# A change to a kernel

A Trainium2 kernel in raw Bass. Each change is traced through the code before it is run; then its result is given, and at the end why.

## The inputs

The reference program's inputs, by name, type and shape:

~~~text
x: float32 [8, 128, 512]
itok_B_6_15: int32 [8]
itok_B_3_7: int32 [8]
itok_B_1_14: int32 [8]
condB_coeff: float32 [8]
mask_Bx4096x4096_ik1: int32 [8, 512, 512]
L0_cond_base_weight: float32 [512, 512]
L0_cond_base_bias: float32 [512]
L0_cond_lora_A_w: float32 [32, 16, 512]
L0_cond_lora_B_w: float32 [32, 512, 16]
L1_cond_weight: float32 [8, 512, 512]
L2_cond_weight: float32 [16, 512, 512]
L3_cond_W: float32 [512, 512]
L3_cond_b: float32 [512]
~~~

## The kernel

This version passes the check below. Lines that stand in the diff are not repeated here, as marked.

~~~python
from contextlib import ExitStack
import concourse.bass as bass
from concourse import mybir
ALU = mybir.AluOpType
ACT = mybir.ActivationFunctionType
F32 = mybir.dt.float32
F32R = mybir.dt.float32r
I32 = mybir.dt.int32
P = 128
Q = 32
def adapter_chain(nc, x, ids_lora, ids_w1, ids_w2, coeff, mask, base_w, base_b, lora_a, lora_b, w1, w2, w3, b3, out):
    NB, S, D = x.shape
    C = D // P
    R = lora_a.shape[1]
    KB = D // Q
    assert S == P and D == P * C and 2 * R == Q and R * C <= P
    ctx = ExitStack()
    with ctx:
        def sb(name, shape, dt=F32):
            return ctx.enter_context(nc.sbuf_tensor(name, shape, dt))
        def ps(name, shape):
            return ctx.enter_context(nc.psum_tensor(name, shape, F32))
        def sem(name):
            return ctx.enter_context(nc.semaphore(name))
        ident = sb("ident", [P, P])
        ids = sb("ids", [1, 3 * NB], I32)
        coeff_all = sb("coeff_all", [P, NB])
        bias_rows = sb("bias_rows", [2, D])
        bias_hi = sb("bias_hi", [2, D], F32R)
        bias_lo = sb("bias_lo", [2, D], F32R)
        ones2 = sb("ones2", [2, P], F32R)
        bias3 = sb("bias3", [2, D], F32R)
        base_raw = sb("base_raw", [P, C, D])
        w3_raw = sb("w3_raw", [P, C, D])
        base_hi = sb("base_hi", [P, C, D], F32R)
        base_lo = sb("base_lo", [P, C, D], F32R)
        w3_hi = sb("w3_hi", [P, C, D], F32R)
        w3_lo = sb("w3_lo", [P, C, D], F32R)
        w1_raw = sb("w1_raw", [P, KB, P])
        w2_raw = sb("w2_raw", [P, KB, P])
        w1_t = sb("w1_t", [P, C, D])
        w2_t = sb("w2_t", [P, C, D])
        w1_hi = sb("w1_hi", [P, C, D], F32R)
        w1_lo = sb("w1_lo", [P, C, D], F32R)
        w2_hi = sb("w2_hi", [P, C, D], F32R)
        w2_lo = sb("w2_lo", [P, C, D], F32R)
        mask_raw = sb("mask_raw", [P, C * D], I32)
        sign = sb("sign", [P, C, D], F32R)
        a_raw = sb("a_raw", [R, D])
        lora_at = sb("lora_at", [P, C, 3, 2 * R], F32R)
        b_raw = sb("b_raw", [3 * Q, KB, R])
        b_t = sb("b_t", [3 * Q, D])
        h_stack = sb("h_stack", [P, S], F32R)
        b_stack = sb("b_stack", [P, D], F32R)
        x_n = [sb(f"x{l}_n", [P, D]) for l in range(4)]
        x_hi = [sb(f"x{l}_hi", [P, C, S], F32R) for l in range(4)]
        x_lo = [sb(f"x{l}_lo", [P, C, S], F32R) for l in range(4)]
        diff = sb("diff", [P, D])
        y_n = sb("y_n", [P, D])
        ps_31 = ps("ps_31", [P, D])
        ps_sign = ps("ps_sign", [P, D])
        ps_20 = ps("ps_20", [P, D])
        ps_xt = [ps(f"ps_xt{k}", [P, C, S]) for k in range(2)]
        ps_lora = ps("ps_lora", [P, 512])
        ps_wt = [ps(f"ps_wt{k}", [P, C, P]) for k in range(2)]
        ps_h = ps_lora[0:3 * 2 * R, 0:S]
        ps_at = ps_lora[:, S:S + C * R].rearrange("p (c r) -> p c r", c=C)
        ids_ld = sem("ids_ld")
        coeff_ld = sem("coeff_ld")
        bias_ld = sem("bias_ld")
        bias_put = [sem(f"bias_put{k}") for k in range(2)]
        base_ld = [sem(f"base_ld{k}") for k in range(C)]
        w3_ld = sem("w3_ld")
        x_ld = sem("x_ld")
        a_ld = sem("a_ld")
        b_ld = sem("b_ld")
        w1_ld = sem("w1_ld")
        w2_ld = sem("w2_ld")
        mask_ld = sem("mask_ld")
        y_st = sem("y_st")
        ident_zero = sem("ident_zero")
        ident_ok = sem("ident_ok")
# ... lines 83 to 92 stand in the diff
        x_ok = [None] + [sem(f"x{l}_ok") for l in range(1, 4)]
        mm = [sem(f"mm{l}") for l in range(4)]
        mm_sign = sem("mm_sign")
        a_tp = sem("a_tp")
        a_hi_ok = sem("a_hi_ok")
        a_lo_ok = sem("a_lo_ok")
        h_mm = sem("h_mm")
        h_hi_ok = sem("h_hi_ok")
        h_lo_ok = sem("h_lo_ok")
        b_tp = sem("b_tp")
        b_hi_ok = sem("b_hi_ok")
        b_lo_ok = sem("b_lo_ok")
        w1_tp = sem("w1_tp")
        w2_tp = sem("w2_tp")
        w1_hi_ok = sem("w1_hi_ok")
        w2_hi_ok = sem("w2_hi_ok")
        w1_lo_ok = sem("w1_lo_ok")
        w2_lo_ok = sem("w2_lo_ok")
# ... lines 111 to 167 stand in the diff
            for k, v in enumerate((base_b, b3)):
                pool.dma_start(bias_rows[k:k + 1], v.rearrange("(a b) -> a b", a=1)).then_inc(bias_ld, 16)
            nc.gpsimd.memset(ident[:], 0.0).then_inc(ident_zero, 1)
            pool.wait_ge(ident_zero, 1)
            nc.gpsimd.affine_select(out=ident[:], in_=ident[:], compare_op=ALU.not_equal, fill=1.0, base=0,
                                    pattern=[[-1, P]], channel_multiplier=1).then_inc(ident_ok, 1)
            pool.wait_ge(ident_ok, 1)
            nc.gpsimd.memset(ones2[:].bitcast(F32), 1.0).then_inc(ones_ok, 1)
            pool.wait_ge(ones_ok, 1)
# ... lines 177 to 423 stand in the diff
def kernel(**inputs):
    import numpy as _np
    import concourse.bacc as _bacc
    from concourse import mybir as _mybir
    from concourse.bass_utils import run_bass_kernel_spmd as _run
    nc = _bacc.Bacc("TRN2", target_bir_lowering=False, num_devices=1)
    arrays, args = {}, []
    for name in _INS:
        a = _np.ascontiguousarray(inputs[name])
        arrays[f"in_{name}_dram"] = a
        args.append(nc.dram_tensor(f"in_{name}_dram", a.shape, _mybir.dt.from_np(a.dtype), kind="ExternalInput").ap())
    shape = inputs['x'].shape
    args.append(nc.dram_tensor("out_0_dram", shape, _mybir.dt.from_np(_np.dtype('float32')), kind="ExternalOutput").ap())
    adapter_chain(nc, *args)
    r = _run(nc, [arrays], core_ids=[0])
    return r.results[0]["out_0_dram"]
~~~

## The check

Each version is built for the chip and then run in the instruction-level simulator with its race detector on. The run must end, and the outputs must be finite and agree with the reference within bounds. A version can fail by a data race, a semaphore race, a deadlock, NaN or inf, wrong values, a read of memory that it has not written, or a refusal by the build. The simulator fills memory that was never written with NaN and refuses most reads of bytes that still belong to an earlier tile.

## Change 1, to the kernel above

~~~diff
--- before.py
+++ after.py
@@ -83,10 +83,11 @@
         ones_ok = sem("ones_ok")
         bias_hi_ok = sem("bias_hi_ok")
         bias_lo_ok = sem("bias_lo_ok")
-        diag_ok = sem("diag_ok")
-        shared_tp = sem("shared_tp")
-        shared_hi = sem("shared_hi")
-        shared_lo = sem("shared_lo")
+        base_diag_ok = sem("base_diag_ok")
+        w3_diag_ok = sem("w3_diag_ok")
+        unit_tp = sem("unit_tp")
+        unit_hi = sem("unit_hi")
+        unit_lo = sem("unit_lo")
         x_tp = [sem(f"x{l}_tp") for l in range(4)]
         x_hi_ok = [sem(f"x{l}_hi_ok") for l in range(4)]
         x_lo_ok = [sem(f"x{l}_lo_ok") for l in range(4)]
@@ -111,57 +112,80 @@
         sign_ok = sem("sign_ok")
         diff_ok = sem("diff_ok")
         y_ok = sem("y_ok")
-        LAST = NB + 3
         LOOP = (4, NB)
-        def run_steps(eng, step):
-            for t in range(LOOP[0]):
-                step(t, [0 <= t - l < NB for l in range(4)])
-            with eng.Fori(*LOOP) as t:
-                step(t, [True] * 4)
-            for t in range(LOOP[1], LAST):
-                step(t, [0 <= t - l < NB for l in range(4)])
-        def after(eng, s, n):
+        BASE, W1, W2, W3 = range(0, 4 * C, C)
+        WARM_UP = 8
+        def before(eng, s, n):
             if not isinstance(n, int) or n > 0:
                 eng.wait_ge(s, n)
+        def spare(l, b):
+            return 3 - l if isinstance(b, int) and (l, b) in ((0, 1), (3, NB - 1)) else l
         halves = [(h * C // 2, (h + 1) * C // 2) for h in range(2)]
-        WARM_UP = 8
+        unit_bank = [ps_wt[0][:], ps_wt[1][:], ps_sign[:].rearrange("p (c o) -> p c o", c=C)]
         block = ctx.enter_context(nc.Block())
         @block.sync
         def _(sp):
-            sp.dma_start(x_n[0][:], x[0]).then_inc(x_ld, 16)
+            def index(k, b, count):
+                return sp.value_load(ids[0:1, bass.ds(b + k * NB, 1)], min_val=0, max_val=count - 1)
+            def load_x(b):
+                before(sp, x_tp[0], b)
+                sp.dma_start(x_n[0][:], x[bass.ds(b, 1)].rearrange("a s d -> (a s) d")).then_inc(x_ld, 16)
+            def load_lora(b):
+                i = index(0, b, lora_a.shape[0])
+                before(sp, a_tp, b)
+                sp.dma_start(a_raw[:], lora_a[bass.ds(i, 1)].rearrange("a r d -> (a r) d")).then_inc(a_ld, 16)
+                before(sp, b_tp, b)
+                for q in range(3):
+                    sp.dma_start(b_raw[q * Q:(q + 1) * Q],
+                                 lora_b[bass.ds(i, 1)].rearrange("a (p k) r -> (a p) k r", k=KB)).then_inc(b_ld, 16)
+            def load_first(dst, weights, k, s):
+                i = index(k, 0, weights.shape[0])
+                sp.dma_start(dst[:].rearrange("p k j -> p (k j)").rearrange("p (n i) -> p n i", i=D),
+                             weights[bass.ds(i, 1)].rearrange("a (n p) i -> (a p) n i", p=P)).then_inc(s, 16)
+            def load_adapter(dst, weights, k, b, tp, s):
+                i = index(k, b, weights.shape[0])
+                if isinstance(b, int) and b == 1:
+                    sp.wait_ge(unit_tp, (W1, W2)[k - 1] + C)
+                else:
+                    sp.wait_ge(tp, (b - 1) * C)
+                for q in range(P // Q):
+                    src = weights[bass.ds(i, 1), :, q * P:(q + 1) * P]
+                    sp.dma_start(dst[q * Q:(q + 1) * Q], src.rearrange("a (k r) i -> (a r) k i", r=Q)).then_inc(s, 16)
+            def load_mask(b):
+                before(sp, sign_ok, b)
+                sp.dma_start(mask_raw[:], mask[bass.ds(b, 1)].rearrange("a (p c) o -> (a p) (c o)", c=C)).then_inc(mask_ld, 16)
+            def store_y(b):
+                sp.wait_ge(y_ok, b + 1)
+                sp.dma_start(out[bass.ds(b, 1)].rearrange("a s d -> (a s) d"), y_n[:]).then_inc(y_st, 16)
+            def step(t):
+                load_x(t)
+                load_lora(t)
+                load_adapter(w1_raw, w1, 1, t, w1_tp, w1_ld)
+                load_adapter(w2_raw, w2, 2, t, w2_tp, w2_ld)
+                if not isinstance(t, int) or t >= 3:
+                    store_y(t - 3)
+                load_mask(t - 1)
+            load_x(0)
             for k in range(C):
                 sp.dma_start(base_raw[:, k, :], base_w[k * P:(k + 1) * P, :]).then_inc(base_ld[k], 16)
             sp.wait_ge(ids_ld, 3 * 16)
-            def load_adapter(dst, weights, k, t, s):
-                i = sp.value_load(ids[0:1, bass.ds(t + k * NB, 1)], min_val=0, max_val=weights.shape[0] - 1)
-                for q in range(P // Q):
-                    src = weights[bass.ds(i, 1), :, q * P:(q + 1) * P]
-                    sp.dma_start(dst[q * Q:(q + 1) * Q], src.rearrange("a (k r) i -> (a r) k i", r=Q)).then_inc(s, 16)
-            def step(t, on):
-                if on[0]:
-                    if not isinstance(t, int) or t > 0:
-                        sp.wait_ge(x_tp[0], t)
-                        sp.dma_start(x_n[0][:], x[bass.ds(t, 1)].rearrange("a s d -> (a s) d")).then_inc(x_ld, 16)
-                    i = sp.value_load(ids[0:1, bass.ds(t, 1)], min_val=0, max_val=lora_a.shape[0] - 1)
-                    after(sp, a_tp, t)
-                    sp.dma_start(a_raw[:], lora_a[bass.ds(i, 1)].rearrange("a r d -> (a r) d")).then_inc(a_ld, 16)
-                    after(sp, b_tp, t)
-                    for q in range(3):
-                        sp.dma_start(b_raw[q * Q:(q + 1) * Q],
-                                     lora_b[bass.ds(i, 1)].rearrange("a (p k) r -> (a p) k r", k=KB)).then_inc(b_ld, 16)
-                    after(sp, w1_tp, t * C)
-                    load_adapter(w1_raw, w1, 1, t, w1_ld)
-                    after(sp, w2_tp, t * C)
-                    load_adapter(w2_raw, w2, 2, t, w2_ld)
-                    if isinstance(t, int) and t == 0:
-                        sp.dma_start(w3_raw[:], w3.rearrange("(k p) i -> p k i", p=P)).then_inc(w3_ld, 16)
-                if on[3]:
-                    sp.wait_ge(y_ok, t - 2)
-                    sp.dma_start(out[bass.ds(t - 3, 1)].rearrange("a s d -> (a s) d"), y_n[:]).then_inc(y_st, 16)
-                if on[1]:
-                    after(sp, sign_ok, t - 1)
-                    sp.dma_start(mask_raw[:], mask[bass.ds(t - 1, 1)].rearrange("a (p c) o -> (a p) (c o)", c=C)).then_inc(mask_ld, 16)
-            run_steps(sp, step)
+            load_lora(0)
+            load_first(w1_raw, w1, 1, w1_ld)
+            load_x(1)
+            load_lora(1)
+            load_first(w2_raw, w2, 2, w2_ld)
+            load_adapter(w1_raw, w1, 1, 1, w1_tp, w1_ld)
+            load_mask(0)
+            sp.dma_start(w3_raw[:], w3.rearrange("(k p) i -> p k i", p=P)).then_inc(w3_ld, 16)
+            load_adapter(w2_raw, w2, 2, 1, w2_tp, w2_ld)
+            step(2)
+            step(3)
+            with sp.Fori(*LOOP) as t:
+                step(t)
+            store_y(NB - 3)
+            load_mask(NB - 1)
+            store_y(NB - 2)
+            store_y(NB - 1)
             sp.wait_ge(y_st, 16 * NB)
         @block.gpsimd
         def _(pool):
@@ -177,247 +201,395 @@
             nc.gpsimd.memset(h_stack[3 * Q:P].bitcast(F32), 1.0).then_inc(ones_ok, 1)
             pool.wait_ge(ones_ok, 2)
             pool.dma_start(coeff_all[:], coeff.rearrange("(a b) -> a b", a=1).broadcast_to([P, NB])).then_inc(coeff_ld, 16)
+            def add_diag(raw, k, ok):
+                v = raw[:, k, k * P:(k + 1) * P]
+                nc.gpsimd.tensor_tensor(v, v, ident[:], ALU.add).then_inc(ok, 1)
+                pool.wait_ge(ok, k + 1)
+            def w1_rest(b, parts):
+                for h in parts:
+                    a, e = halves[h]
+                    pool.wait_ge(w1_hi_ok, 2 * (b - 1) + h + 1)
+                    nc.gpsimd.tensor_tensor(w1_lo[:, a:e], w1_t[:, a:e], w1_hi[:, a:e].bitcast(F32),
+                                            ALU.subtract).then_inc(w1_lo_ok, 1)
+            for k in range(C):
+                pool.wait_ge(base_ld[k], 16)
+                add_diag(base_raw, k, base_diag_ok)
             pool.wait_ge(bias_lo_ok, 1)
             for k, rows in enumerate((b_stack[3 * Q:3 * Q + 2], bias3[:])):
                 for n, part in enumerate((bias_hi, bias_lo)):
                     pool.dma_start(rows[n:n + 1].bitcast(F32), part[k:k + 1].bitcast(F32)).then_inc(bias_put[k], 16)
-            def step(t, on):
-                if on[0]:
-                    for h, (a, b) in enumerate(halves):
-                        pool.wait_ge(w1_hi_ok, 2 * t + h + 1)
-                        nc.gpsimd.tensor_tensor(w1_lo[:, a:b], w1_t[:, a:b], w1_hi[:, a:b].bitcast(F32),
-                                                ALU.subtract).then_inc(w1_lo_ok, 1)
-            run_steps(pool, step)
+            pool.wait_ge(w3_ld, 16)
+            for k in range(C):
+                add_diag(w3_raw, k, w3_diag_ok)
+            w1_rest(1, [0])
+            w1_rest(2, [0, 1])
+            w1_rest(3, [0, 1])
+            with pool.Fori(*LOOP) as t:
+                w1_rest(t, [0, 1])
         @block.scalar
         def _(act):
             for k, v in enumerate((ids_lora, ids_w1, ids_w2)):
                 act.dma_start(ids[:, k * NB:(k + 1) * NB], v.rearrange("(a b) -> a b", a=1)).then_inc(ids_ld, 16)
-            def shared_round(dst, n):
+            def units_round(dst, n):
                 for k in range(C):
-                    act.wait_ge(shared_tp, n + k + 1)
-                    nc.scalar.activation(dst[:, :, k * P:(k + 1) * P], ps_wt[k % 2][:], ACT.Copy).then_inc(shared_hi, 1)
+                    act.wait_ge(unit_tp, n + k + 1)
+                    nc.scalar.activation(dst[:, :, k * P:(k + 1) * P], unit_bank[(n + k) % 3],
+                                         ACT.Copy).then_inc(unit_hi, 1)
             def x_round(l, b):
                 act.wait_ge(x_tp[l], b + 1)
-                after(act, mm[l], b)
-                nc.scalar.activation(x_hi[l][:], ps_xt[1 - l % 2][:], ACT.Copy).then_inc(x_hi_ok[l], 1)
+                if spare(l, b) == l:
+                    before(act, mm[l], b)
+                nc.scalar.activation(x_hi[spare(l, b)][:], ps_xt[1 - l % 2][:], ACT.Copy).then_inc(x_hi_ok[l], 1)
             def w_round(dst, src, b, tp, used, ok):
                 for h, (a, e) in enumerate(halves):
-                    act.wait_ge(tp, C * b + e)
+                    act.wait_ge(tp, C * (b - 1) + e)
                     if h == 0:
-                        after(act, used, b)
+                        act.wait_ge(used, b)
                     nc.scalar.activation(dst[:, a:e], src[:, a:e], ACT.Copy).then_inc(ok, 1)
+            def w1_round(b):
+                w_round(w1_hi, w1_t, b, w1_tp, mm[1], w1_hi_ok)
+            def w2_round(b):
+                w_round(w2_hi, w2_t, b, w2_tp, mm[2], w2_hi_ok)
+            def a_round(b):
+                act.wait_ge(a_tp, b + 1)
+                before(act, h_mm, b)
+                nc.scalar.activation(lora_at[:, :, :, 0:R], ps_at.unsqueeze(2).broadcast_to([P, C, 3, R]),
+                                     ACT.Copy).then_inc(a_hi_ok, 1)
+            def b_round(b):
+                act.wait_ge(b_tp, b + 1)
+                before(act, mm[0], b)
+                nc.scalar.activation(b_stack[0:3 * Q], b_t[:], ACT.Copy).then_inc(b_hi_ok, 1)
+            def h_round(b):
+                act.wait_ge(h_mm, b + 1)
+                nc.scalar.activation(h_stack[0:3 * Q], ps_h, ACT.Copy).then_inc(h_hi_ok, 1)
+            def x1_out(b):
+                act.wait_ge(mm[0], b + 1)
+                before(act, x_ok[2], b)
+                nc.scalar.activation(x_n[1][:], ps_20[:], ACT.Copy).then_inc(x_ok[1], 1)
+            def signs(b):
+                act.wait_ge(mask_ld, 16 * (b + 1))
+                before(act, mm_sign, b)
+                nc.scalar.activation(sign[:].rearrange("p c o -> p (c o)"), mask_raw[:], ACT.Copy,
+                                     scale=2.0, bias=-1.0).then_inc(sign_ok, 1)
+            def scale_diff(b):
+                act.wait_ge(mm_sign, b + 1)
+                before(act, y_ok, b)
+                nc.scalar.activation(diff[:], ps_sign[:], ACT.Copy,
+                                     scale=coeff_all[:, bass.ds(b, 1)]).then_inc(diff_ok, 1)
+            def step(t):
+                x_round(1, t - 1)
+                scale_diff(t - 3)
+                signs(t - 2)
+                x_round(0, t)
+                a_round(t)
+                w2_round(t - 1)
+                x_round(3, t - 2)
+                b_round(t)
+                h_round(t)
+                w1_round(t)
+                x1_out(t)
+                x_round(2, t - 1)
             act.wait_ge(bias_ld, 2 * 16)
             nc.scalar.activation(bias_hi[:], bias_rows[:], ACT.Copy).then_inc(bias_hi_ok, 1)
             x_round(0, 0)
-            shared_round(base_hi, 0)
+            units_round(base_hi, BASE)
+            a_round(0)
+            x_round(0, 1)
+            b_round(0)
+            h_round(0)
+            x1_out(0)
+            a_round(1)
+            b_round(1)
+            units_round(w1_hi, W1)
+            h_round(1)
+            x_round(1, 0)
+            units_round(w2_hi, W2)
+            x1_out(1)
+            x_round(2, 0)
+            x_round(1, 1)
+            w1_round(1)
+            x_round(0, 2)
+            a_round(2)
+            signs(0)
+            units_round(w3_hi, W3)
+            w2_round(1)
+            x_round(3, 0)
+            b_round(2)
+            h_round(2)
+            w1_round(2)
+            x1_out(2)
+            x_round(2, 1)
             act.wait_ge(coeff_ld, 16)
-            def step(t, on):
-                if on[1]:
-                    x_round(1, t - 1)
-                if on[3]:
-                    act.wait_ge(mm_sign, t - 2)
-                    after(act, y_ok, t - 3)
-                    nc.scalar.activation(diff[:], ps_sign[:], ACT.Copy,
-                                         scale=coeff_all[:, bass.ds(t - 3, 1)]).then_inc(diff_ok, 1)
-                if on[2]:
-                    act.wait_ge(mask_ld, 16 * (t - 1))
-                    after(act, mm_sign, t - 2)
-                    nc.scalar.activation(sign[:].rearrange("p c o -> p (c o)"), mask_raw[:], ACT.Copy,
-                                         scale=2.0, bias=-1.0).then_inc(sign_ok, 1)
-                if on[0]:
-                    if not isinstance(t, int) or t > 0:
-                        x_round(0, t)
-                    act.wait_ge(a_tp, t + 1)
-                    after(act, h_mm, t)
-                    nc.scalar.activation(lora_at[:, :, :, 0:R], ps_at.unsqueeze(2).broadcast_to([P, C, 3, R]),
-                                         ACT.Copy).then_inc(a_hi_ok, 1)
-                if on[1]:
-                    w_round(w2_hi, w2_t, t - 1, w2_tp, mm[2], w2_hi_ok)
-                if on[2]:
-                    x_round(3, t - 2)
-                if on[0]:
-                    act.wait_ge(b_tp, t + 1)
-                    after(act, mm[0], t)
-                    nc.scalar.activation(b_stack[0:3 * Q], b_t[:], ACT.Copy).then_inc(b_hi_ok, 1)
-                    act.wait_ge(h_mm, t + 1)
-                    nc.scalar.activation(h_stack[0:3 * Q], ps_h, ACT.Copy).then_inc(h_hi_ok, 1)
-                    w_round(w1_hi, w1_t, t, w1_tp, mm[1], w1_hi_ok)
-                    act.wait_ge(mm[0], t + 1)
-                    after(act, x_ok[2], t)
-                    nc.scalar.activation(x_n[1][:], ps_20[:], ACT.Copy).then_inc(x_ok[1], 1)
-                if on[1]:
-                    x_round(2, t - 1)
-                if isinstance(t, int) and t == 1:
-                    shared_round(w3_hi, C)
-            run_steps(act, step)
+            step(3)
+            with act.Fori(*LOOP) as t:
+                step(t)
+            x_round(1, NB - 1)
+            scale_diff(NB - 3)
+            signs(NB - 2)
+            w2_round(NB - 1)
+            x_round(3, NB - 2)
+            x_round(2, NB - 1)
+            scale_diff(NB - 2)
+            signs(NB - 1)
+            x_round(3, NB - 1)
+            scale_diff(NB - 1)
         @block.vector
         def _(dve):
-            def shared_diag(raw, k, n):
-                v = raw[:, k, k * P:(k + 1) * P]
-                nc.vector.tensor_tensor(v, v, ident[:], ALU.add).then_inc(diag_ok, 1)
-            def shared_rest(lo, hi, n):
+            def units_rest(lo, hi, n):
                 for k in range(C):
-                    dve.wait_ge(shared_hi, n + k + 1)
-                    nc.vector.tensor_tensor(lo[:, :, k * P:(k + 1) * P], ps_wt[k % 2][:],
-                                            hi[:, :, k * P:(k + 1) * P].bitcast(F32), ALU.subtract).then_inc(shared_lo, 1)
+                    dve.wait_ge(unit_hi, n + k + 1)
+                    nc.vector.tensor_tensor(lo[:, :, k * P:(k + 1) * P], unit_bank[(n + k) % 3],
+                                            hi[:, :, k * P:(k + 1) * P].bitcast(F32), ALU.subtract).then_inc(unit_lo, 1)
             def x_rest(l, b):
                 dve.wait_ge(x_hi_ok[l], b + 1)
-                nc.vector.tensor_tensor(x_lo[l][:], ps_xt[1 - l % 2][:], x_hi[l][:].bitcast(F32),
+                nc.vector.tensor_tensor(x_lo[spare(l, b)][:], ps_xt[1 - l % 2][:], x_hi[spare(l, b)][:].bitcast(F32),
                                         ALU.subtract).then_inc(x_lo_ok[l], 1)
             def w_turn(dst, raw, b, ld, used, tp):
-                dve.wait_ge(ld, 16 * (P // Q) * (b + 1))
-                after(dve, used, 2 * b)
+                dve.wait_ge(ld, 16 + 16 * (P // Q) * b)
+                before(dve, used, 2 * (b - 1))
                 for c in range(C):
                     nc.vector.transpose(dst[:, c, :].rearrange("p (k j) -> p k j", j=Q),
                                         raw[:].rearrange("p k (j c) -> p c k j", c=C)[:, c]).then_inc(tp, 1)
-            dve.wait_ge(ident_ok, 1)
-            for k in range(C):
-                dve.wait_ge(base_ld[k], 16)
-                shared_diag(base_raw, k, 0)
-                if k == 0:
-                    dve.wait_ge(bias_hi_ok, 1)
-                    nc.vector.tensor_tensor(bias_lo[:], bias_rows[:], bias_hi[:].bitcast(F32), ALU.subtract).then_inc(bias_lo_ok, 1)
-                    x_rest(0, 0)
-            shared_rest(base_lo, base_hi, 0)
-            def step(t, on):
-                if on[1]:
-                    w_turn(w2_t, w2_raw, t - 1, w2_ld, w2_lo_ok, w2_tp)
-                    x_rest(1, t - 1)
-                if on[0]:
-                    dve.wait_ge(b_ld, 3 * 16 * (t + 1))
-                    after(dve, b_lo_ok, t)
-                    nc.vector.transpose(b_t[:].rearrange("q (p k) -> q k p", k=KB),
-                                        b_raw[:].unsqueeze(2).broadcast_to([3 * Q, KB, 2, R])).then_inc(b_tp, 1)
-                if on[3]:
-                    dve.wait_ge(diff_ok, t - 2)
-                    dve.wait_ge(mm[3], t - 2)
-                    after(dve, y_st, 16 * (t - 3))
-                    nc.vector.tensor_tensor(y_n[:], ps_31[:], diff[:], ALU.add).then_inc(y_ok, 1)
-                if on[2]:
-                    dve.wait_ge(mm[2], t - 1)
-                    nc.vector.tensor_tensor(x_n[3][:], ps_20[:], x_n[2][:], ALU.add).then_inc(x_ok[3], 1)
-                if on[0]:
-                    if not isinstance(t, int) or t > 0:
-                        x_rest(0, t)
-                    dve.wait_ge(a_hi_ok, t + 1)
-                    nc.vector.tensor_tensor(lora_at[:, :, :, R:2 * R], ps_at.unsqueeze(2).broadcast_to([P, C, 3, R]),
-                                            lora_at[:, :, :, 0:R].bitcast(F32), ALU.subtract).then_inc(a_lo_ok, 1)
-                    w_turn(w1_t, w1_raw, t, w1_ld, w1_lo_ok, w1_tp)
-                if on[1]:
-                    if on[2]:
-                        dve.wait_ge(x_ok[3], t - 1)
-                    dve.wait_ge(mm[1], t)
-                    nc.vector.tensor_tensor(x_n[2][:], ps_31[:], x_n[1][:], ALU.add).then_inc(x_ok[2], 1)
-                if on[2]:
-                    x_rest(3, t - 2)
-                if on[0]:
-                    dve.wait_ge(b_hi_ok, t + 1)
-                    nc.vector.tensor_tensor(b_stack[2 * Q:3 * Q], b_t[2 * Q:3 * Q], b_stack[2 * Q:3 * Q].bitcast(F32),
-                                            ALU.subtract).then_inc(b_lo_ok, 1)
-                    dve.wait_ge(h_hi_ok, t + 1)
-                    nc.vector.tensor_tensor(h_stack[Q:2 * Q], ps_h[Q:2 * Q], h_stack[Q:2 * Q].bitcast(F32),
-                                            ALU.subtract).then_inc(h_lo_ok, 1)
-                if on[1]:
-                    for h, (a, e) in enumerate(halves):
-                        dve.wait_ge(w2_hi_ok, 2 * (t - 1) + h + 1)
-                        nc.vector.tensor_tensor(w2_lo[:, a:e], w2_t[:, a:e], w2_hi[:, a:e].bitcast(F32),
-                                                ALU.subtract).then_inc(w2_lo_ok, 1)
-                    x_rest(2, t - 1)
-                if isinstance(t, int) and t == 1:
-                    dve.wait_ge(w3_ld, 16)
-                    for k in range(C):
-                        shared_diag(w3_raw, k, C)
-                    shared_rest(w3_lo, w3_hi, C)
-            run_steps(dve, step)
+            def w1_turn(b):
+                w_turn(w1_t, w1_raw, b, w1_ld, w1_lo_ok, w1_tp)
+            def w2_turn(b):
+                w_turn(w2_t, w2_raw, b, w2_ld, w2_lo_ok, w2_tp)
+            def w_rest(lo, t_, hi, b, hi_ok, lo_ok, parts):
+                for h in parts:
+                    a, e = halves[h]
+                    dve.wait_ge(hi_ok, 2 * (b - 1) + h + 1)
+                    nc.vector.tensor_tensor(lo[:, a:e], t_[:, a:e], hi[:, a:e].bitcast(F32), ALU.subtract).then_inc(lo_ok, 1)
+            def w2_rest(b):
+                w_rest(w2_lo, w2_t, w2_hi, b, w2_hi_ok, w2_lo_ok, [0, 1])
+            def a_rest(b):
+                dve.wait_ge(a_hi_ok, b + 1)
+                nc.vector.tensor_tensor(lora_at[:, :, :, R:2 * R], ps_at.unsqueeze(2).broadcast_to([P, C, 3, R]),
+                                        lora_at[:, :, :, 0:R].bitcast(F32), ALU.subtract).then_inc(a_lo_ok, 1)
+            def b_turn(b):
+                dve.wait_ge(b_ld, 3 * 16 * (b + 1))
+                before(dve, b_lo_ok, b)
+                nc.vector.transpose(b_t[:].rearrange("q (p k) -> q k p", k=KB),
+                                    b_raw[:].unsqueeze(2).broadcast_to([3 * Q, KB, 2, R])).then_inc(b_tp, 1)
+            def b_rest(b):
+                dve.wait_ge(b_hi_ok, b + 1)
+                nc.vector.tensor_tensor(b_stack[2 * Q:3 * Q], b_t[2 * Q:3 * Q], b_stack[2 * Q:3 * Q].bitcast(F32),
+                                        ALU.subtract).then_inc(b_lo_ok, 1)
+            def h_rest(b):
+                dve.wait_ge(h_hi_ok, b + 1)
+                nc.vector.tensor_tensor(h_stack[Q:2 * Q], ps_h[Q:2 * Q], h_stack[Q:2 * Q].bitcast(F32),
+                                        ALU.subtract).then_inc(h_lo_ok, 1)
+            def x2_out(b):
+                before(dve, x_ok[3], b)
+                dve.wait_ge(mm[1], b + 1)
+                nc.vector.tensor_tensor(x_n[2][:], ps_31[:], x_n[1][:], ALU.add).then_inc(x_ok[2], 1)
+            def x3_out(b):
+                dve.wait_ge(mm[2], b + 1)
+                nc.vector.tensor_tensor(x_n[3][:], ps_20[:], x_n[2][:], ALU.add).then_inc(x_ok[3], 1)
+            def y_out(b):
+                dve.wait_ge(diff_ok, b + 1)
+                dve.wait_ge(mm[3], b + 1)
+                before(dve, y_st, 16 * b)
+                nc.vector.tensor_tensor(y_n[:], ps_31[:], diff[:], ALU.add).then_inc(y_ok, 1)
+            def step(t):
+                w2_turn(t - 1)
+                x_rest(1, t - 1)
+                b_turn(t)
+                y_out(t - 3)
+                x3_out(t - 2)
+                x_rest(0, t)
+                a_rest(t)
+                w1_turn(t)
+                x2_out(t - 1)
+                x_rest(3, t - 2)
+                b_rest(t)
+                h_rest(t)
+                w2_rest(t - 1)
+                x_rest(2, t - 1)
+            dve.wait_ge(bias_hi_ok, 1)
+            nc.vector.tensor_tensor(bias_lo[:], bias_rows[:], bias_hi[:].bitcast(F32), ALU.subtract).then_inc(bias_lo_ok, 1)
+            x_rest(0, 0)
+            units_rest(base_lo, base_hi, BASE)
+            a_rest(0)
+            b_turn(0)
+            x_rest(0, 1)
+            b_rest(0)
+            h_rest(0)
+            b_turn(1)
+            a_rest(1)
+            b_rest(1)
+            units_rest(w1_lo, w1_hi, W1)
+            h_rest(1)
+            x_rest(1, 0)
+            w1_turn(1)
+            units_rest(w2_lo, w2_hi, W2)
+            x2_out(0)
+            x_rest(2, 0)
+            x_rest(1, 1)
+            w_rest(w1_lo, w1_t, w1_hi, 1, w1_hi_ok, w1_lo_ok, [1])
+            w2_turn(1)
+            x3_out(0)
+            x_rest(0, 2)
+            a_rest(2)
+            b_turn(2)
+            units_rest(w3_lo, w3_hi, W3)
+            w1_turn(2)
+            x2_out(1)
+            x_rest(3, 0)
+            b_rest(2)
+            h_rest(2)
+            w2_rest(1)
+            x_rest(2, 1)
+            step(3)
+            with dve.Fori(*LOOP) as t:
+                step(t)
+            w2_turn(NB - 1)
+            x_rest(1, NB - 1)
+            y_out(NB - 3)
+            x3_out(NB - 2)
+            x_rest(3, NB - 2)
+            x2_out(NB - 1)
+            w2_rest(NB - 1)
+            x_rest(2, NB - 1)
+            x3_out(NB - 1)
+            y_out(NB - 2)
+            x_rest(3, NB - 1)
+            y_out(NB - 1)
         @block.tensor
         def _(pe):
-            def shared_turn(raw, n):
+            def units_turn(raw, n, ready):
                 for k in range(C):
-                    pe.wait_ge(diag_ok, n + k + 1)
-                    after(pe, shared_lo, n + k - 1)
+                    pe.wait_ge(*ready(k))
+                    before(pe, unit_lo, n + k - 2)
+                    bank = unit_bank[(n + k) % 3]
                     for c in range(C):
-                        last = nc.tensor.transpose(ps_wt[k % 2][:, c, :], raw[:, k, c:D:C], ident[:])
-                    last.then_inc(shared_tp, 1)
-            def x_turn(l):
+                        last = nc.tensor.transpose(bank[:, c, :], raw[:, k, c:D:C], ident[:])
+                    last.then_inc(unit_tp, 1)
+            def x_turn(l, b):
+                if l == 0:
+                    pe.wait_ge(x_ld, 16 * (b + 1))
+                else:
+                    pe.wait_ge(x_ok[l], b + 1)
+                if l == 0 and isinstance(b, int) and b == 1:
+                    pe.wait_ge(x_lo_ok[0], 1)
                 for c in range(C):
                     last = nc.tensor.transpose(ps_xt[1 - l % 2][:, c, :], x_n[l][:, c:D:C], ident[:])
                 last.then_inc(x_tp[l], 1)
-            def products(dst, l, hi, lo, closes=True):
+            def a_turn(b):
+                if isinstance(b, int):
+                    pe.wait_ge(a_ld, 16 * (b + 1))
                 for c in range(C):
-                    nc.tensor.matmul(dst, x_hi[l][:, c], hi[:, c], start=(c == 0), stop=False)
-                    nc.tensor.matmul(dst, x_hi[l][:, c], lo[:, c], start=False, stop=False)
-                    last = nc.tensor.matmul(dst, x_lo[l][:, c], hi[:, c], start=False, stop=(closes and c == C - 1))
+                    last = nc.tensor.transpose(ps_at[:, c, :], a_raw[:, c:D:C], ident[0:R, 0:R])
+                last.then_inc(a_tp, 1)
+            def products(dst, x, hi, lo, chunks=range(C), closes=True):
+                for c in chunks:
+                    nc.tensor.matmul(dst, x_hi[x][:, c], hi[:, c], start=(c == 0), stop=False)
+                    nc.tensor.matmul(dst, x_hi[x][:, c], lo[:, c], start=False, stop=False)
+                    last = nc.tensor.matmul(dst, x_lo[x][:, c], hi[:, c], start=False, stop=(closes and c == C - 1))
                 return last
+            def h_products(b):
+                pe.wait_ge(x_lo_ok[0], b + 1)
+                pe.wait_ge(a_lo_ok, b + 1)
+                for c in range(C):
+                    a = lora_at[:, c].rearrange("p n r -> p (n r)")
+                    nc.tensor.matmul(ps_h, a, x_hi[spare(0, b)][:, c], start=(c == 0), stop=False)
+                    last = nc.tensor.matmul(ps_h, a, x_lo[spare(0, b)][:, c], start=False, stop=(c == C - 1))
+                last.then_inc(h_mm, 1)
+            def layer0(b):
+                products(ps_20[:], spare(0, b), base_hi, base_lo, closes=False)
+                pe.wait_ge(h_lo_ok, b + 1)
+                pe.wait_ge(b_lo_ok, b + 1)
+                nc.tensor.matmul(ps_20[:], h_stack[0:3 * Q + 2], b_stack[0:3 * Q + 2],
+                                 start=False, stop=True).then_inc(mm[0], 1)
+            def layer1(b, between=None):
+                pe.wait_ge(x_lo_ok[1], b + 1)
+                if isinstance(b, int) and b == 0:
+                    pe.wait_ge(unit_lo, W1 + C)
+                else:
+                    pe.wait_ge(w1_lo_ok, 2 * b)
+                before(pe, y_ok, b - 1)
+                products(ps_31[:], 1, w1_hi, w1_lo, range(0, C // 2))
+                if between:
+                    between()
+                products(ps_31[:], 1, w1_hi, w1_lo, range(C // 2, C)).then_inc(mm[1], 1)
+            def layer2(b):
+                pe.wait_ge(x_lo_ok[2], b + 1)
+                if isinstance(b, int) and b == 0:
+                    pe.wait_ge(unit_lo, W2 + C)
+                else:
+                    pe.wait_ge(w2_lo_ok, 2 * b)
+                products(ps_20[:], 2, w2_hi, w2_lo).then_inc(mm[2], 1)
+            def layer3_signs(b):
+                pe.wait_ge(x_lo_ok[3], b + 1)
+                pe.wait_ge(sign_ok, b + 1)
+                before(pe, diff_ok, b)
+                for c in range(C):
+                    nc.tensor.matmul(ps_sign[:], x_hi[spare(3, b)][:, c], sign[:, c], start=(c == 0), stop=False)
+                    last = nc.tensor.matmul(ps_sign[:], x_lo[spare(3, b)][:, c], sign[:, c], start=False, stop=(c == C - 1))
+                last.then_inc(mm_sign, 1)
+            def layer3(b, chunks=range(C)):
+                last = products(ps_31[:], spare(3, b), w3_hi, w3_lo, chunks, closes=False)
+                if C - 1 in chunks:
+                    nc.tensor.matmul(ps_31[:], ones2[:], bias3[:], start=False, stop=True).then_inc(mm[3], 1)
+            def step(t):
+                layer3_signs(t - 3)
+                layer3(t - 3)
+                x_turn(1, t - 1)
+                layer2(t - 2)
+                pe.wait_ge(a_ld, 16 * (t + 1))
+                x_turn(0, t)
+                a_turn(t)
+                layer1(t - 1, lambda: x_turn(3, t - 2))
+                h_products(t)
+                layer0(t)
+                x_turn(2, t - 1)
             pe.wait_ge(ident_ok, 1)
             for k in range(WARM_UP):
-                nc.tensor.transpose(ps_sign[:, 0:P], ident[:], ident[:])
-            pe.wait_ge(x_ld, 16)
-            x_turn(0)
-            shared_turn(base_raw, 0)
-            def step(t, on):
-                if on[3]:
-                    pe.wait_ge(x_lo_ok[3], t - 2)
-                    pe.wait_ge(sign_ok, t - 2)
-                    after(pe, diff_ok, t - 3)
-                    for c in range(C):
-                        nc.tensor.matmul(ps_sign[:], x_hi[3][:, c], sign[:, c], start=(c == 0), stop=False)
-                        last = nc.tensor.matmul(ps_sign[:], x_lo[3][:, c], sign[:, c], start=False, stop=(c == C - 1))
-                    last.then_inc(mm_sign, 1)
-                    if isinstance(t, int) and t == 3:
-                        pe.wait_ge(shared_lo, 2 * C)
-                        pe.wait_ge(bias_put[1], 2 * 16)
-                    products(ps_31[:], 3, w3_hi, w3_lo, closes=False)
-                    nc.tensor.matmul(ps_31[:], ones2[:], bias3[:], start=False, stop=True).then_inc(mm[3], 1)
-                if on[1]:
-                    pe.wait_ge(x_ok[1], t)
-                    x_turn(1)
-                if on[2]:
-                    pe.wait_ge(x_lo_ok[2], t - 1)
-                    pe.wait_ge(w2_lo_ok, 2 * (t - 1))
-                    products(ps_20[:], 2, w2_hi, w2_lo).then_inc(mm[2], 1)
-                if on[0]:
-                    pe.wait_ge(a_ld, 16 * (t + 1))
-                    pe.wait_ge(x_ld, 16 * (t + 1))
-                    if isinstance(t, int) and t == 0:
-                        nc.tensor.transpose(ps_sign[:, 0:P], ident[:], ident[:])
-                    else:
-                        x_turn(0)
-                    for c in range(C):
-                        last = nc.tensor.transpose(ps_at[:, c, :], a_raw[:, c:D:C], ident[0:R, 0:R])
-                    last.then_inc(a_tp, 1)
-                if on[1]:
-                    pe.wait_ge(x_lo_ok[1], t)
-                    pe.wait_ge(w1_lo_ok, 2 * t)
-                    if on[3]:
-                        pe.wait_ge(y_ok, t - 2)
-                    products(ps_31[:], 1, w1_hi, w1_lo).then_inc(mm[1], 1)
-                if on[2]:
-                    pe.wait_ge(x_ok[3], t - 1)
-                    x_turn(3)
-                if on[0]:
-                    pe.wait_ge(x_lo_ok[0], t + 1)
-                    pe.wait_ge(a_lo_ok, t + 1)
-                    for c in range(C):
-                        a = lora_at[:, c].rearrange("p n r -> p (n r)")
-                        nc.tensor.matmul(ps_h, a, x_hi[0][:, c], start=(c == 0), stop=False)
-                        last = nc.tensor.matmul(ps_h, a, x_lo[0][:, c], start=False, stop=(c == C - 1))
-                    last.then_inc(h_mm, 1)
-                    if isinstance(t, int) and t == 0:
-                        pe.wait_ge(shared_lo, C)
-                        pe.wait_ge(ones_ok, 2)
-                    products(ps_20[:], 0, base_hi, base_lo, closes=False)
-                    pe.wait_ge(h_lo_ok, t + 1)
-                    pe.wait_ge(b_lo_ok, t + 1)
-                    if isinstance(t, int) and t == 0:
-                        pe.wait_ge(bias_put[0], 2 * 16)
-                    nc.tensor.matmul(ps_20[:], h_stack[0:3 * Q + 2], b_stack[0:3 * Q + 2],
-                                     start=False, stop=True).then_inc(mm[0], 1)
-                if on[1]:
-                    pe.wait_ge(x_ok[2], t)
-                    x_turn(2)
-                if isinstance(t, int) and t == 1:
-                    shared_turn(w3_raw, C)
-            run_steps(pe, step)
+                nc.tensor.transpose(ps_31[:, 0:P], ident[:], ident[:])
+            x_turn(0, 0)
+            units_turn(base_raw, BASE, lambda k: (base_diag_ok, k + 1))
+            a_turn(0)
+            x_turn(0, 1)
+            h_products(0)
+            pe.wait_ge(unit_lo, BASE + C)
+            pe.wait_ge(ones_ok, 2)
+            pe.wait_ge(bias_put[0], 2 * 16)
+            layer0(0)
+            a_turn(1)
+            units_turn(w1_raw[:].rearrange("p k j -> p (k j)").rearrange("p (n i) -> p n i", i=D), W1, lambda k: (w1_ld, 16))
+            h_products(1)
+            x_turn(1, 0)
+            layer0(1)
+            units_turn(w2_raw[:].rearrange("p k j -> p (k j)").rearrange("p (n i) -> p n i", i=D), W2, lambda k: (w2_ld, 16))
+            layer1(0)
+            x_turn(2, 0)
+            x_turn(1, 1)
+            layer2(0)
+            x_turn(0, 2)
+            a_turn(2)
+            units_turn(w3_raw, W3, lambda k: (w3_diag_ok, k + 1))
+            layer1(1, lambda: x_turn(3, 0))
+            h_products(2)
+            layer0(2)
+            x_turn(2, 1)
+            pe.wait_ge(unit_lo, W3 + C)
+            pe.wait_ge(bias_put[1], 2 * 16)
+            step(3)
+            with pe.Fori(*LOOP) as t:
+                step(t)
+            layer3_signs(NB - 3)
+            layer3(NB - 3)
+            x_turn(1, NB - 1)
+            layer2(NB - 2)
+            layer1(NB - 1, lambda: x_turn(3, NB - 2))
+            layer3_signs(NB - 2)
+            x_turn(2, NB - 1)
+            layer3(NB - 2, range(C // 2))
+            layer2(NB - 1)
+            layer3(NB - 2, range(C // 2, C - 1))
+            x_turn(3, NB - 1)
+            layer3(NB - 2, range(C - 1, C))
+            layer3_signs(NB - 1)
+            layer3(NB - 1)
 _INS = ['x', 'itok_B_6_15', 'itok_B_3_7', 'itok_B_1_14', 'condB_coeff', 'mask_Bx4096x4096_ik1',
         'L0_cond_base_weight', 'L0_cond_base_bias', 'L0_cond_lora_A_w', 'L0_cond_lora_B_w',
         'L1_cond_weight', 'L2_cond_weight', 'L3_cond_W', 'L3_cond_b']
~~~

### Trace

1. Hunks in order.
- Semaphores: `diag_ok`/`shared_*` become `base_diag_ok`, `w3_diag_ok`, `unit_tp/hi/lo`.
- Helpers: `before`, `spare`, and `unit_bank` over `ps_wt[0]`, `ps_wt[1]`, `ps_sign`.
- SP: loads are reordered. The first w1/w2 arrive in row blocks by `load_first`, later ones by `load_adapter`.
- Pool: takes both diagonal adds and most `w1_lo` halves.
- ACT, DVE, PE: hand-written prologue, `step(3)`, loop over 4..NB-1, and hand-written tail. PE warm-up moves to `ps_31`. Layer 1 is split around a transpose, and layer 3 of NB-2 is split into three.

2. Shapes. The eight PSUM tensors and a one-bank `[P, D]` fit D=512, C=4, KB=16, R=16. So `BASE, W1, W2, W3` = 0, 4, 8, 12. SBUF and PSUM allocations do not grow.

3. Does `load_first` give the layout that `w_turn` gives? Row block n of the weight lies in `raw[:, n, :]`. `bank[:, c, :]` from `raw[:, k, c:D:C]` holds W[128k+o, 4p+c], stored at `dst[:, :, k*P:(k+1)*P]`. In `w_turn`, `raw[32q+r, k, i]` = W[32k+r, 128q+i], which becomes `dst[32q+j, c, 32k+r]` = W[32k+r, 4(32q+j)+c]. These match. W1 and W2 take no diagonal, and `x2_out`/`x3_out` add the residual; base and w3 get it from `add_diag`.

4. Unit banks. Unit u uses bank u%3: base 0,1,2,0; w1 1,2,0,1; w2 2,0,1,2; w3 0,1,2,0. PE waits `unit_lo` ≥ u-2, so unit u-3 has been read by DVE, and by ACT before it through `unit_hi`. `ps_sign`, last used by unit 14, is next written by `layer3_signs(0)`, after `pe.wait_ge(unit_lo, W3 + C)`.

5. Raw weights. `w1_ld` is 16 after the first load and rises by 64 per b. `w_turn(b=1)` waits 16+64=80. The overwrite waits `unit_tp` ≥ 8 (w1) or 12 (w2). For b=2 it waits `w1_tp` ≥ 4. The first wait of 16 precedes any further increment, because `unit_tp` follows it. Each later load is issued only after the previous one was consumed, so no two groups share the count.

6. `w1_lo_ok` for b=1 comes from two engines: Pool `w1_rest(1, [0])` and DVE's `[1]`. Can some other increment make 2? Pool's b=2 half needs `w1_hi_ok` ≥ 3. ACT's `w1_round(2)` first waits `mm[1]` ≥ 2, which follows PE's wait of 2 in `layer1(1)`. Hence 2 means exactly those two. Overwriting `w1_lo` after b=0 is covered by `mm[1]` ≥ 1 inside `w1_round(1)`. Afterwards only Pool increments.

7. `spare`. `x_round(0,1)` writes `x_hi[3]` without waiting; nothing has used it. `h_products(1)` and `layer0(1)` read index 3. `x_round(3,0)` overwrites it with no `mm[3]` wait, but ACT passed `x1_out(1)` with `mm[0]` ≥ 2 earlier. `x_round(3,NB-1)` writes index 0, whose last reader is `layer0(NB-1)`; the last loop trip's `x1_out` waited `mm[0]` ≥ NB. DVE's lo writes follow the hi semaphore.

8. `ps_xt` prologue. Bank 1 takes x0(0), x0(1), x2(0), x0(2), x2(1). The guards are `x_lo_ok[0]` ≥ 1 in `x_turn`, ≥ 2 in `h_products(1)`, `x_lo_ok[2]` ≥ 1 in `layer2(0)`, and `x_lo_ok[0]` ≥ 3 in `h_products(2)`. Bank 0 takes x1(0), x1(1), x3(0), x1(2), guarded by `x_lo_ok[1]` ≥ 1 and ≥ 2, then `x_lo_ok[3]` ≥ 1 in `layer3_signs(0)`. Every reuse has its wait.

9. `ps_20`. `layer0(1)` comes after `x_turn(1,0)` waited `x_ok[1]` ≥ 1. `layer2(0)` comes after `x_ok[1]` ≥ 2, and `layer0(2)` after `x_ok[3]` ≥ 1. `ps_31`: `layer1(1)` after `x_ok[2]` ≥ 1, `layer3(0)` after ≥ 2, `layer1(2)` after `y_ok` ≥ 1. `ps_lora`: `a_turn(1)` follows `h_lo_ok` ≥ 1 in `layer0(0)`, and `h_products` waits `a_lo_ok`. No collision shows.

10. Is the prologue a cycle? `load_x(1)` needs `x_tp[0]`=1; `load_lora(1)` needs `a_tp`, `b_tp`=1, given by PE's `a_turn(0)` and DVE's `b_turn(0)`. PE's second x transpose needs only that load and `x_rest(0,0)`. `layer0(0)` gets b and h parts from ACT and DVE, both before `a_round(1)`. w1 units follow `b_round(1)`/`b_rest(1)` on both engines. `x1_out(1)` needs `x_ok[2]`=1, from `layer1(0)`, which needs `unit_lo` 8 and `x_lo_ok[1]` 1, both earlier. `w1_turn(1)` needs `unit_tp` 8 only. w3 reaches Pool after `unit_tp` 8. `load_lora(2)` needs `a_tp`, `b_tp` = 2, already given. `w2_turn(1)` needs `unit_tp` 12. The third trip drains too: `w1_turn(2)` needs `w1_lo_ok` 2 and `w1_tp` 4.

11. Step 3 and a middle trip. SP's adapter load for w2 b=3 waits `w2_tp` ≥ 8, produced by the first call of DVE's `step(3)`. `y_out(0)` needs `mm[3]` 1 and `diff_ok` 1; both follow `signs(0)`. The transpose inside `layer1` goes to another bank, and `start=(c == 0)` keeps the second half accumulating. `x_n[1]` is rewritten after `mm[0]`, behind `x_turn(1,b-1)` on PE; `x_n[2]` and `x_n[3]` are held likewise by `mm[1]` and `mm[2]`.

12. Tail. `range(2)`, `range(2,3)`, `range(3,4)` cover four chunks; only the last satisfies `C - 1 in chunks`. `layer2(NB-1)` between them writes `ps_20`, free after `x_ok[3]` ≥ NB-1. The x3(NB-1) transpose needs `x3_out(NB-1)`, placed before `y_out(NB-2)` on DVE, so no cycle forms with `mm[3]`.

13. `layer3(NB-1)` overwrites `ps_31` with no `y_ok` wait. Is `y_out(NB-2)` finished? `layer3_signs(NB-1)` waits `x_lo_ok[3]` ≥ NB, incremented by `x_rest(3, NB-1)`, which DVE executes after `y_out(NB-2)`. The Trainium skill's PSUM page calls the VectorE queue strict FIFO, and its VectorE page says the next op normally waits for the pipe to drain. The read is over.

14. Counts at the end. Stores run 0, the loop's 1..NB-4, then NB-3..NB-1; masks reach NB-1; `y_st` reaches 16·NB. `coeff_ld`, `ones_ok`, `bias_put` waits all survive. Pool's new adds touch SBUF only, after `base_ld`/`w3_ld` and `ident_ok`, so they are legal.

15. Weighing: no fault was followed to a failure. The riskiest new access is the unguarded-looking `ps_31` write in the tail, closed by `pe.wait_ge(x_lo_ok[l]...)` in the form `pe.wait_ge(x_lo_ok[3], b + 1)`. Second is the two-engine `w1_lo_ok`, closed by `act.wait_ge(used, b)`. If one of these is judged more strictly, a race would appear; the forecast is a pass.

Verdict before the run: it passes the check (chance of passing: 85 in 100).

### Result

The version passed the check.

## Why change 1 passed

A near version failed with a data race:

~~~text
PsumBankConflict: PSUM bank conflict (core 0): Activation READ(ps_lora) and the earlier PE WRITE(ps_lora) both use PSUM bank 5, partitions 0-31, and nothing orders them: the earlier instruction is PE instruction #48 and engine Activation is only synchronized with PE instructions through #44.
Prior Instruction I-1132 :  PE Matmult out=[dt.float32@ps_lora_set+176:[[512, 128], [1, 16]]] in=[dt.float32@ident_set:[[128, 16], [1, 16]], dt.float32@a_raw_set+3:[[512, 16], [4, 128]]] start_tensor_calc=True stop_tensor_calc=True is_transpose=True tile_size=(32, 128) tile_position=(0, 0)  update:S[a_tp]++1
[cut]
~~~

From that version to this one:

~~~diff
--- before.py
+++ after.py
@@ -298,9 +298,9 @@
             b_round(0)
             h_round(0)
+            x1_out(0)
             a_round(1)
-            x1_out(0)
             b_round(1)
+            units_round(w1_hi, W1)
             h_round(1)
-            units_round(w1_hi, W1)
             x_round(1, 0)
             units_round(w2_hi, W2)
@@ -415,9 +415,9 @@
             b_rest(0)
             h_rest(0)
+            b_turn(1)
             a_rest(1)
-            b_turn(1)
             b_rest(1)
+            units_rest(w1_lo, w1_hi, W1)
             h_rest(1)
-            units_rest(w1_lo, w1_hi, W1)
             x_rest(1, 0)
             w1_turn(1)
@@ -551,11 +551,11 @@
             x_turn(0, 1)
             h_products(0)
-            a_turn(1)
             pe.wait_ge(unit_lo, BASE + C)
             pe.wait_ge(ones_ok, 2)
             pe.wait_ge(bias_put[0], 2 * 16)
             layer0(0)
+            a_turn(1)
+            units_turn(w1_raw[:].rearrange("p k j -> p (k j)").rearrange("p (n i) -> p n i", i=D), W1, lambda k: (w1_ld, 16))
             h_products(1)
-            units_turn(w1_raw[:].rearrange("p k j -> p (k j)").rearrange("p (n i) -> p n i", i=D), W1, lambda k: (w1_ld, 16))
             x_turn(1, 0)
             layer0(1)
~~~

The easiest place to break is the single bank `ps_lora`, which holds both `ps_h` and `ps_at`. In the prologue, an `a_turn(1)` issued too early would write `ps_at` while `ps_h` of b=0 may still be read by ACT in `h_round(0)` and by DVE in `h_rest(0)`. Here `a_turn(1)` follows `layer0(0)`, whose `pe.wait_ge(h_lo_ok, b + 1)` waits for `h_rest(0)`; that instruction itself waits for `h_hi_ok` from `h_round(0)`.

The near version issued `a_turn(1)` straight after `h_products(0)`. ACT knew PE only through `h_mm`. Counting 8 warm-ups, 4 x transposes, 16 base transposes, 4 + 4 more and 8 h matmuls gives 44; the four of `a_turn(1)` end at #48. That matches "through #44", the `a_tp` update and offset 176 = 128 + 3·16. The message does not name the ACT reader, but only `h_round(0)` fits: its `h_mm` wait reaches #44, while `a_round(0)` before it has waited only for the first `a_tp`, at #32, and `a_round(1)` after it waits for the second, at #48.

The columns are disjoint, so the rule is the PSUM page's: different engines may not touch one bank and quadrant at once. The message applies the same rule. `h_products(1)` is held in turn by `a_lo_ok`, and `a_turn(2)` by `h_lo_ok` ≥ 2 in `layer0(1)`.

The trace in hindsight. Step 9 decided it: "`a_turn(1)` follows `h_lo_ok` ≥ 1 in `layer0(0)`" is exactly the order that the near version lacked. Step 15 ranked the tail write of `ps_31` and the two-engine `w1_lo_ok` above it; both orders hold in the code, and the pass agrees.

Step 10 is false in one place: "`w1_turn(1)` needs `unit_tp` 8 only". It waits `w1_ld` ≥ 80, and SP issues that load after `load_lora(1)`, which also waits `a_tp` ≥ 1 and `b_tp` ≥ 1. Both are given before the w1 units, so no cycle follows.

The recounts of units, `spare`, loads and stores hold. The pass settles the race and deadlock doubts for the checker; a chip was not run.

To carry over. When a prologue is reordered by hand and two PSUM views share one bank and quadrant, check for each early write that waits order it against every other engine's reads of that bank and quadrant, including reads of other columns.
